# A change to a kernel

A Trainium2 kernel in raw Bass. Each change is traced through the code before it is run; then its result is given, and at the end why.

## The inputs

From the reference program:

~~~python
kernel_name = 'mk_perceiver_d1_seqx_r2_88ca54'
~~~

The reference program's inputs, by name, type and shape:

~~~text
x: float32 [8, 64, 512]
ctx_1024: float32 [8, 512, 512]
L0_xattn_w_cq: float32 [512]
L0_xattn_b_cq: float32 []
L0_xattn_w_c: float32 [512]
L0_xattn_b_c: float32 []
L0_xattn_w_q: float32 [512]
L0_xattn_b_q: float32 []
L0_xattn_W_l: float32 [512, 2048]
L0_xattn_b_l: float32 [512]
L0_attn_Wqkv_w: float32 [1536, 512]
L0_attn_Wqkv_b: float32 [1536]
L0_attn_conv_w: float32 [512, 512, 3]
L0_attn_conv_b: float32 [512]
L0_attn_out_w: float32 [512, 512]
L0_attn_out_b: float32 [512]
L0_ffn_gate_w: float32 [14, 512]
L0_ffn_w1: float32 [14, 512, 1024]
L0_ffn_b1: float32 [14, 1024]
L0_ffn_w2: float32 [14, 1024, 512]
L0_ffn_b2: float32 [14, 512]
~~~

## The kernel

This version passes the check below. Parts that the changes do not touch are left out, as marked.

~~~python
from contextlib import ExitStack
import concourse.bass as bass
from concourse import mybir
F32 = mybir.dt.float32
F32R = mybir.dt.float32r
I32 = mybir.dt.int32
U32 = mybir.dt.uint32
BF16 = mybir.dt.bfloat16
ALU = mybir.AluOpType
ACT = mybir.ActivationFunctionType
AX = mybir.AxisListType
P = 128
B, S = 8, 64
D = 512
Q = 512
KT = D // P
N = B * S
NT = N // P
H, DH = 16, 32
HR = P // DH
E, F = 14, 1024
FT = F // P
MAX_BLOCKS = E + (2 * N - 1) // P + 1
OVER = MAX_BLOCKS - E
EPS = 1e-5
MASKED = -1e30
CLIP = 100.0
# ... lines 28 to 31 left out
def perceiver_kernel(nc, t, out):
    ctx = ExitStack()
    with ctx:
        def sb(name, shape, dt=F32):
            return ctx.enter_context(nc.sbuf_tensor(name, shape, dt))
        def overlaid(name, rounded_name, shape):
            with nc.sbuf_tensor(name, shape, F32) as plain:
                pass
# ... lines 40 to 50 stand in the diff
        ident_bf = sb("ident_bf", [P, P], BF16)
# ... lines 52 to 59 stand in the diff
        gate = sb("gate", [P, KT, E])
        bl_row = sb("bl_row", [P, D]); ob_row = sb("ob_row", [P, D])
        b2_sb = sb("b2_sb", [E, D])
        x_res = sb("x_res", [P, NT, D])
        cn = sb("cn", [P, NT, D])
# ... lines 65 to 71 left out
        conv = w1_tiles[:, 0:3 * KT, :]
        wo = w1_tiles[:, 3 * KT:4 * KT, :]
        wqkv = sb("wqkv", [P, KT, 3 * D])
        A1, w1_hi = overlaid("A1", "w1_hi", [P, 2 * 2 * KT * Q])
        w1_hi = w1_hi[:, :].rearrange("p (u n) -> p u n", u=2)
        ctxT = A1[:, 0:2 * KT * Q].rearrange("p (j k q) -> p j k q", j=2, k=KT)
        ctxN = A1[:, 2 * KT * Q:].rearrange("p (j k d) -> p j k d", j=2, k=KT)
        qT = A1[:, 0:2048].rearrange("p (k n) -> p k n", k=KT)
# ... lines 80 to 86 stand in the diff
        ccT = A2[:, 4096:6144].rearrange("p (k n) -> p k n", k=KT)
# ... lines 88 to 92 left out
        xg = A2[:, 0:1024].rearrange("p (u d) -> p u d", u=2)
        hpre = A2[:, 2048:3072]
        hT = A2[:, 3072:5120].rearrange("p (u f n) -> p u f n", u=2, f=FT)
        ysb = A2[:, 5120:6144].rearrange("p (u d) -> p u d", u=2)
# ... lines 97 to 102 stand in the diff
        msum = sb("msum", [P, NT])
# ... lines 104 to 106 left out
        lg = sb("lg", [P, NT, E]); lgc = sb("lgc", [P, NT, E]); lneg = sb("lneg", [P, NT]); top2 = sb("top2", [P, NT, 2])
# ... lines 108 to 129 stand in the diff
        ctxT_in, ctxN_in = sem("ctxT_in"), sem("ctxN_in")
        wl_in = [sem(f"wl_in{i}") for i in range(4)]
        w1_in, w2_in, b1_in = ([sem(f"{w}_in{u}") for u in range(2)] for w in ("w1", "w2", "b1"))
        consts, pool_step = sem("consts"), sem("pool_step")
        dve_step, act_step = sem("dve_step"), sem("act_step")
        normed = sem("normed")
        cT_psum, cT_ready, cw_ready = sem("cT_psum"), sem("cT_ready"), sem("cw_ready")
        s_psum, nmax_ready, exp_done, r_psum = map(sem, ("s_psum", "nmax_ready", "exp_done", "r_psum"))
        aT_psum, aT_ready, cq_psum, c2q_ready = map(sem, ("aT_psum", "aT_ready", "cq_psum", "c2q_ready"))
        c2qT_psum, c2qT_ready, cc_ready = map(sem, ("c2qT_psum", "c2qT_ready", "cc_ready"))
        m_ready, mT_psum, msub_ready, mexp_done = map(sem, ("m_ready", "mT_psum", "msub_ready", "mexp_done"))
        mn_ready, mn_psum, batt_ready, q2c_psum = map(sem, ("mn_ready", "mn_psum", "batt_ready", "q2c_psum"))
        cqT_ready, z_psum, pads_ready = sem("cqT_ready"), sem("z_psum"), sem("pads_ready")
        v_ready, fill_taken = sem("v_ready"), sem("fill_taken")
        filled = sem("filled")
        vx_in = [sem(f"vx_in{n}") for n in range(NT)]
# ... lines 146 to 159 stand in the diff
        y_taken = sem("y_taken")
        y_free = [sem(f"y_free{u}") for u in range(2)]
        y_gathered = [sem(f"y_gathered{n}") for n in range(NT)]
        final_ready, out_stored = sem("final_ready"), sem("out_stored")
        block = ctx.enter_context(nc.Block())
        def tile(n):
            return slice(n * P, (n + 1) * P)
        def turn_bank(l, n):
            return TB if l == 2 else TR if n % 2 == 0 else MI
        BEFORE = [("qk", 0, f) for f in range(0, 2 * KT, 2)]
# ... lines 170 to 179 left out
        FILLS = BEFORE + [f for slots in SLOTS for f in slots
# ... lines 181 to 187 left out
        def _(sp):
# ... lines 189 to 216 left out
            sp.dma_start(wqkv[:, :, :], t["wqkvT"].rearrange("(k p) n -> p k n", p=P)).then_inc(wqkv_in, 16)
            load_ctxN(3)
            sp.dma_start(conv, t["convT"].rearrange("(k p) n -> p k n", p=P)).then_inc(conv_in, 16)
            sp.dma_start(wo, t["woT"].rearrange("(k p) n -> p k n", p=P)).then_inc(wo_in, 16)
            sp.wait_ge(z_psum, NT)
# ... lines 222 to 224 left out
            for n in range(NT):
                sp.wait_ge(v_ready, n + 1)
                for j in range(2):
# ... lines 228 to 250 stand in the diff
                                 t["w1"][bass.ds(e, 1)].rearrange("o (k p) f -> p (o k) f", p=P)) \
                        .then_inc(w1_in[u], 16)
            for n in range(NT):
                sp.wait_ge(final_ready, n + 1)
                sp.dma_start(out[tile(n), :], got[:, n, 0, :]).then_inc(out_stored, 16)
            sp.wait_ge(out_stored, 16 * NT)
        @block.scalar
        def _(act):
# ... lines 259 to 290 left out
            def take(g):
                act.wait_ge(filled, g + 1)
                what, n = FILLS[g][0:2]
                bank = FB[g % 2]
                if what == "v":
                    nc.scalar.activation(vN[:, n, :], bank[:, :], ACT.Copy).then_inc(fill_taken, 1)
# ... lines 297 to 303 stand in the diff
                        f = FILLS[g][2] + i
# ... lines 305 to 322 left out
            def exp_logits(n):
                act.wait_ge(top_ready, n + 1)
                nc.scalar.activation(lg[:, n, :], lgc[:, n, :], ACT.Exp, bias=lneg[:, n:n + 1],
                                     accum_out=lsum[:, n:n + 1]).then_inc(lexp_done, 1)
                nc.scalar.activation(top2[:, n, :], top[:, n, 0:2], ACT.Exp, bias=lneg[:, n:n + 1]) \
                    .then_inc(lexp_done, 1)
            for g in range(len(BEFORE)):
                take(g)
            for m in range(2 * NT):
# ... lines 332 to 336 left out
                for what in SLOTS[m][1:]:
                    if what in FILLS:
# ... lines 339 to 347 stand in the diff
                for f in range(FT):
                    if f == 0:
                        act.wait_ge(b1_in[u], loaded)
                    ins = nc.scalar.activation(hT[:, u, f, :], HT[f // 4][:, tile(f % 4)], ACT.Gelu,
                                               bias=b1_sb[:, u, f:f + 1])
# ... lines 353 to 359 stand in the diff
                for k in range(KT):
# ... lines 361 to 365 left out
            pairs = pair_count(act)
            gelu(0, 0, 16)
            with act.Fori(1, pairs) as i:
                for u in range(2):
# ... lines 370 to 380 left out
                    act.dma_start(b1_sb[:, u, :], t["b1T"][bass.ds(e, 1)].rearrange("o p f -> p (o f)")) \
# ... lines 382 to 396 stand in the diff
            nc.gpsimd.affine_select(out=before[:, :], in_=before[:, :], pattern=[[1, P]], compare_op=ALU.is_gt,
                                    fill=0.0, base=0, channel_multiplier=-1).then_inc(consts, 1)
            for j in range(2):
                pool.wait_ge(consts, 2 + j)
                v = causal[S * j:S * (j + 1), :]
                nc.gpsimd.affine_select(out=v, in_=v, pattern=[[-1, S]], compare_op=ALU.is_ge, fill=MASKED,
# ... lines 403 to 414 stand in the diff
                                        hrec[:, m % 2, :].unsqueeze(2).to_broadcast([P, H, S]),
                                        ALU.mult).then_inc(pr_ready, 1)
            pool.wait_ge(z_psum, NT)
# ... lines 418 to 458 stand in the diff
        def _(dve):
            step = [0]
            def link(ins):
                step[0] += 1
                ins.then_inc(dve_step, 1)
                dve.wait_ge(dve_step, step[0])
            def norm(n):
                link(nc.vector.bn_stats(st[:, n, :], x_res[:, n, :]))
                link(nc.vector.bn_aggr(mv[:, n, :], st[:, n, :]))
# ... lines 468 to 477 stand in the diff
            for n in range(NT):
                norm(n)
# ... lines 480 to 488 stand in the diff
                for k in range(KT):
                    nc.vector.tensor_scalar(cwT[:, k, tile(n)], cT[:, k, tile(n)], wcq[:, k:k + 1], wq[:, k:k + 1],
                                            ALU.mult, ALU.add).then_inc(cw_ready, 1)
            for n in range(NT):
                dve.wait_ge(normed, NT)
                nc.vector.tensor_tensor(x_res[:, n, :], x_res[:, n, :], bl_row[:, :], ALU.add).then_inc(dve_step, 1)
# ... lines 495 to 568 left out
            def choose(n):
                dve.wait_ge(lg_psum, n + 1)
                nc.vector.tensor_copy(lgc[:, n, :], LG).then_inc(lg_taken, 1)
                dve.wait_ge(lg_taken, n + 1)
                link(nc.vector.max(top[:, n, :], lgc[:, n, :]))
                nc.vector.tensor_scalar(lneg[:, n:n + 1], top[:, n, 0:1], -1.0, None, ALU.mult).then_inc(top_ready, 1)
                link(nc.vector.max_index(topi[:, n, :], top[:, n, :], lgc[:, n, :]))
                link(nc.vector.tensor_copy(topf[:, n, :], topi[:, n, 0:2]))
# ... lines 577 to 582 stand in the diff
                    finish(0)
                sums(m)
                if m < NT:
                    dve.wait_ge(normed, 2 * NT)
# ... lines 587 to 589 left out
            finish(1)
# ... lines 591 to 628 stand in the diff
                                         .to_broadcast([P, NT, 2]), ALU.mult))
            link(nc.vector.tensor_reduce(wsum[:, :], top2[:, :, :], AX.X, ALU.add))
            link(nc.vector.tensor_scalar(wsum[:, :], wsum[:, :], 1e-10, None, ALU.max))
            link(nc.vector.reciprocal(wsum[:, :], wsum[:, :]))
            link(nc.vector.tensor_tensor(wk[:, :, :], top2[:, :, :], wsum[:, :].unsqueeze(2)
                                         .to_broadcast([P, NT, 2]), ALU.mult))
# ... lines 635 to 657 stand in the diff
            nc.vector.tensor_copy(wselT[:, :, :], pb[7][0:E, :].rearrange("e (t n) -> e t n", t=NT)) \
                .then_inc(y_taken, 1)
            for n in range(NT):
                dve.wait_ge(b2_psum, n + 1)
                nc.vector.tensor_tensor(base[:, n, :], pb[n][:, :], cn[:, n, :], ALU.add).then_inc(base_ready, 1)
            def take_xT(b, u):
                dve.wait_ge(xT_psum, b + 1)
# ... lines 665 to 677 left out
            def take_y(b, u, turn):
                dve.wait_ge(y_psum, b + 1)
# ... lines 680 to 685 stand in the diff
            take_h(1, 1)
            with dve.Fori(1, pairs) as i:
                for u in range(2):
                    take_xT(2 * i + u, u)
                    split_lo(2 * i + u, u)
# ... lines 691 to 706 stand in the diff
            def transposes(bank, src):
                for k in range(KT):
                    ins = nc.tensor.transpose(bank[:, tile(k)], src[:, tile(k)], ident[:, :])
                return ins
            def turn_normed(l):
                for n in range(NT):
                    pe.wait_ge(normed, NT * l + n + 1)
                    if n >= 2 or l:
                        pe.wait_ge(cT_ready, NT * l + n - 1 if n >= 2 else NT * l)
                    transposes(turn_bank(l, n), cn[:, n, :]).then_inc(cT_psum, 1)
# ... lines 717 to 778 left out
            for n in range(NT):
                for k in range(KT):
                    at = Q2C + k * B + 2 * n
# ... lines 782 to 787 left out
            def fill(slot):
                if slot is None:
                    return
                what, n = slot[0:2]
# ... lines 792 to 826 left out
            def scores(m, half):
                n = m % NT
                if half == 0:
                    if m:
                        pe.wait_ge(sub_ready, m)
                    if m >= NT:
                        last = ("conv", n, KT - 1)
                    else:
                        last = BEFORE[-1] if n < 2 else ("qk", 1, 6)
# ... lines 836 to 841 left out
                for c in range(KT):
                    for b in range(2):
                        r = 2 * half + b
                        for j in range(2):
                            rows = slice(DH * r, DH * (r + 1))
                            cols = slice(n * P + S * j, n * P + S * (j + 1))
                            at = 2 * P * half + S * c
# ... lines 849 to 860 left out
            def outputs(m, w):
                n, u = m % NT, m % 2
                if w == 0:
                    pe.wait_ge(pT_ready, 2 * m + 2)
                    if m:
                        pe.wait_ge(o_ready, 2 * m)
                    if m < NT:
                        pe.wait_ge(vx_in[n], 32)
                else:
                    pe.wait_ge(o_psum, 2 * m + 1)
                for r in range(HR):
                    for hp in range(2):
                        h = HR * (2 * hp + w) + r
                        for j in range(2):
                            v = vN if w == j else vX
                            at = 2 * P * w + P * hp + S * j
                            ins = mm(PO[DH * r:DH * (r + 1), at:at + S],
                                     v[S * w:S * (w + 1), n, DH * h:DH * (h + 1)],
                                     prT[S * w:S * (w + 1), u, 4 * (r % 2) + 2 * (r // 2) + hp, S * j:S * (j + 1)],
                                     start=True, stop=True)
                ins.then_inc(o_psum, 1)
            def out_project(n):
# ... lines 883 to 890 left out
                for k in range(KT):
                    ins = mm(FB[g % 2][:, :], cT[:, k, tile(n)], wo[:, k, :], start=(k == 0), stop=(k == KT - 1))
                ins.then_inc(out_psum, 1)
# ... lines 894 to 906 stand in the diff
                scores(m, 0)
# ... lines 908 to 916 left out
                if m:
                    outputs(m - 1, 1)
# ... lines 919 to 942 stand in the diff
            ins.then_inc(wselT_psum, 1)
# ... lines 944 to 951 stand in the diff
            def hidden(b, u):
# ... lines 953 to 957 left out
                for k in range(KT):
                    pe.wait_ge(lo_ready, KT * b + k + 1)
                    for c in range(2):
                        at = slice(k * F + c * 512, k * F + (c + 1) * 512)
                        mm(HP[u][c][:, :], xr[:, 0, u, k, :], w1_hi[:, u, at], start=(k == 0), stop=False)
                        mm(HP[u][c][:, :], xr[:, 0, u, k, :], w1_lo[:, u, at], start=False, stop=False)
                        ins = mm(HP[u][c][:, :], xr[:, 1, u, k, :], w1_hi[:, u, at], start=False,
                                 stop=(k == KT - 1))
# ... lines 966 to 971 stand in the diff
                    ins = nc.tensor.transpose(HT[f // 4][:, tile(f % 4)], hpre[:, tile(f)], ident[:, :])
                ins.then_inc(hT_psum, 1)
            def output(b, u, loaded):
                pe.wait_ge(gelu_done, b + 1)
                pe.wait_ge(w2_in[u], loaded)
                pe.wait_ge(y_taken, b + 1)
# ... lines 978 to 980 left out
            pairs = pair_count(pe)
# ... lines 982 to 992 left out
# ... lines 993 to 999 stand in the diff
# ... lines 1000 to 1032 left out
~~~

## The check

Each version is built for the chip and then run in the instruction-level simulator with its race detector on. The run must end, and the outputs must be finite and agree with the reference within bounds. A version can fail by a data race, a semaphore race, a deadlock, NaN or inf, wrong values, a read of memory that it has not written, or a refusal by the build. The simulator fills memory that was never written with NaN and refuses most reads of bytes that still belong to an earlier tile.

## Change 1, to the kernel above

~~~diff
--- before.py
+++ after.py
@@ -40,11 +40,10 @@
             return plain, sb(rounded_name, shape, F32R)
         def sem(name):
             return ctx.enter_context(nc.semaphore(name))
-        h_dram = nc.dram_tensor("h_dram", [N, D], F32).ap()
-        token_of_slot = nc.dram_tensor("token_of_slot", [MAX_BLOCKS * P, 1], I32).ap()
-        y_dram = nc.dram_tensor("y_dram", [MAX_BLOCKS * P, D], F32).ap()
+        rows_dram = nc.dram_tensor("rows_dram", [MAX_BLOCKS * P, D], F32).ap()
         ident = sb("ident", [P, P])
-        ones = sb("ones", [P, P])
+        ones = sb("ones", [P, E])
+        ones_bf = sb("ones_bf", [P, P], BF16); before_bf = sb("before_bf", [P, P], BF16)
         before = sb("before", [P, P])
         expert_row_i = sb("expert_row_i", [P, E], I32); over_row_i = sb("over_row_i", [P, OVER], I32)
         causal = sb("causal", [P, S])
@@ -52,8 +51,7 @@
         causal_bf = sb("causal_bf", [P, 8, S], BF16)
         expert_row = sb("expert_row", [P, E])
         over_row = sb("over_row", [P, OVER])
-        token_id = sb("token_id", [P, NT], I32)
-        zeros_i = sb("zeros_i", [P, MAX_BLOCKS], I32)
+        slot_row = sb("slot_row", [P, 2 * P])
         wcq = sb("wcq", [P, KT]); wq = sb("wq", [P, KT]); wc = sb("wc", [P, KT])
         scal = sb("scal", [P, 3]); bsum = sb("bsum", [P, 1])
         qkv_b = sb("qkv_b", [P, 3 * KT]); conv_b = sb("conv_b", [P, KT])
@@ -80,7 +78,10 @@
         kT = A1[:, 2048:4096].rearrange("p (k n) -> p k n", k=KT)
         vN = A1[:, 4096:6144].rearrange("p (t n) -> p t n", t=NT)
         vX = A1[:, 6144:8192].rearrange("p (t n) -> p t n", t=NT)
-        got = A1[:, 0:2 * NT * D].rearrange("p (t c d) -> p t c d", t=NT, c=2)
+        wqkv_flat = wqkv[:, :, :].rearrange("p k n -> p (k n)")
+        got = wqkv_flat[:, 0:2 * NT * D].rearrange("p (t c d) -> p t c d", t=NT, c=2)
+        last_w = wqkv_flat[:, 4096:5120].rearrange("p (t s) -> p t s", t=NT)
+        last_wT = wqkv_flat[:, 5120:6144].rearrange("p (u t n) -> p u t n", u=2, t=NT)
         A2 = sb("A2", [P, 3 * KT * N + KT * B * (S + 2)])
         cwT = A2[:, 0:2048].rearrange("p (k n) -> p k n", k=KT)
         c2qT = A2[:, 2048:4096].rearrange("p (k n) -> p k n", k=KT)
@@ -97,6 +98,7 @@
         base = A2[:, 6144:8192].rearrange("p (t d) -> p t d", t=NT)
         att = sb("att", [P, Q]); zero_rows = att
         attT = sb("attT", [P, KT, P]); c2q = sb("c2q", [P, D])
+        slot_row_i = c2q[:, 0:2 * P].bitcast(I32); last_w2 = c2q[:, 2 * P:4 * P]
         st = sb("st", [P, NT, 6]); mv = sb("mv", [P, NT, 2])
         sd = sb("sd", [P, NT]); rstd = sb("rstd", [P, NT])
         nmax = sb("nmax", [P, NT]); asum = sb("asum", [P, NT]); arec = sb("arec", [P, NT])
@@ -108,22 +110,25 @@
         lsum = sb("lsum", [P, NT])
         top = sb("top", [P, NT, 8]); topi = sb("topi", [P, NT, 8], U32); topf = sb("topf", [P, NT, 2])
         wsum = sb("wsum", [P, NT]); wk = sb("wk", [P, NT, 2])
-        oh = sb("oh", [P, 2, NT, E]); sel = sb("sel", [P, NT, E]); wsel = sb("wsel", [P, NT, E])
+        oh = sb("oh", [P, 2, NT, E]); wsel = sb("wsel", [P, NT, E])
         wtmp = sb("wtmp", [P, NT, E]); wselT = sb("wselT", [E, NT, P])
-        pos = sb("pos", [P, NT, E]); cnt = sb("cnt", [P, E]); nb = sb("nb", [P, E])
-        nbt = sb("nbt", [P, E]); incl = sb("incl", [P, E]); start_over = sb("start_over", [P, E])
-        far = sb("far", [P, NT, E]); slot = sb("slot", [P, NT, E]); near = sb("near", [P, E])
+        sel = sb("sel", [P, NT, E], BF16); sel_before = sb("sel_before", [P, NT, E], BF16)
+        limit = sb("limit", [P, E]); offset = sb("offset", [P, E]); more = sb("more", [P, NT, E])
+        made = sb("made", [P, NT, E]); shift = sb("shift", [P, E]); far = sb("far", [P, E]); cnt = sb("cnt", [P, 2 * E])
+        slot = sb("slot", [P, E])
+        slot_c = sb("slot_c", [P, 2, E]); key = sb("key", [P, NT, E]); base_slot = sb("base_slot", [P, 1])
         slot_k = sb("slot_k", [P, 2, NT]); slot_i = sb("slot_i", [P, 2, NT], I32)
-        bm1 = sb("bm1", [P, OVER, E]); bm2 = sb("bm2", [P, OVER, E])
+        rel = sb("rel", [P, 2, NT]); early = sb("early", [P, 2, NT]); wgot = sb("wgot", [P, 2, NT])
+        bm = wqkv_flat[:, 4096:4096 + OVER * NT * E].rearrange("p (o t e) -> p o t e", o=OVER, t=NT)
         blk_f = sb("blk_f", [P, MAX_BLOCKS]); blk_i = sb("blk_i", [P, MAX_BLOCKS], I32)
         np_f = sb("np_f", [P, 4]); np_s = sb("np_s", [P, 2]); pairs_i = sb("pairs_i", [P, 2], I32)
-        b1_sb = sb("b1_sb", [P, 2, FT]); tok_sb = sb("tok_sb", [P, 2], I32)
+        b1_sb = sb("b1_sb", [P, 2, FT])
         banks = ctx.enter_context(nc.psum_tensor("banks", [P, 8, 512], F32))
         pb = [banks[:, i, :] for i in range(8)]
         Z = pb[0:4]
         SC, TR, CQ, MI = pb[4:8]
         FB, PT, TB, PS, PO = pb[0:2], pb[2:4], pb[4], banks[:, 5:7, :], pb[7]
-        LG = pb[4][:, 0:E]
+        LG = pb[6][:, 0:E]
         CNT = pb[5]
         HP, HT, XT, YP = (pb[0:2], pb[2:4]), pb[4:6], pb[6], pb[7]
         x_in, wqkv_in, conv_in, wo_in, params_in = map(sem, ("x_in", "wqkv_in", "conv_in", "wo_in", "params_in"))
@@ -146,14 +151,17 @@
         half_scored, sc_psum, sub_ready, pexp_done = map(sem, ("half_scored", "sc_psum", "sub_ready", "pexp_done"))
         hrec_ready, pr_ready, pT_psum, pT_ready = map(sem, ("hrec_ready", "pr_ready", "pT_psum", "pT_ready"))
         o_psum, o_ready, out_psum, out_taken = map(sem, ("o_psum", "o_ready", "out_psum", "out_taken"))
-        h_stored, lg_psum, lg_taken, lexp_done = map(sem, ("h_stored", "lg_psum", "lg_taken", "lexp_done"))
+        lg_psum, lg_taken, lexp_done = map(sem, ("lg_psum", "lg_taken", "lexp_done"))
         top_ready = sem("top_ready")
+        before_ready, last_psum, last_taken = sem("before_ready"), sem("last_psum"), sem("last_taken")
+        count_taken = sem("count_taken")
+        lastT_psum, last_ready, slot_row_made = sem("lastT_psum"), sem("last_ready"), sem("slot_row_made")
         sel_ready, count_psum, wsel_ready, wselT_psum = map(sem, ("sel_ready", "count_psum", "wsel_ready", "wselT_psum"))
         b2_psum, base_ready = sem("b2_psum"), sem("base_ready")
-        slots_ready, blocks_ready, zeroed, scattered = map(sem, ("slots_ready", "blocks_ready", "zeroed", "scattered"))
-        zero_made, y_zeroed = sem("zero_made"), sem("y_zeroed")
-        tok_in, tok_turn = sem("tok_in"), sem("tok_turn")
-        x_gathered = [sem(f"x_gathered{u}") for u in range(2)]
+        slots_ready, blocks_ready, scattered = map(sem, ("slots_ready", "blocks_ready", "scattered"))
+        zero_made, rows_zeroed = sem("zero_made"), sem("rows_zeroed")
+        gather_turn = sem("gather_turn")
+        xg_in = [sem(f"xg_in{u}") for u in range(2)]
         hi_ready, lo_ready, xT_hi = sem("hi_ready"), sem("lo_ready"), sem("xT_hi")
         xT_psum, xT_ready, h_psum, hpre_ready = map(sem, ("xT_psum", "xT_ready", "h_psum", "hpre_ready"))
         hT_psum, gelu_done, y_psum = map(sem, ("hT_psum", "gelu_done", "y_psum"))
@@ -228,23 +236,25 @@
                     sp.dma_start(vX[S * (1 - j):S * (2 - j), n, :], vN[S * j:S * (j + 1), n, :]) \
                         .then_inc(vx_in[n], 16)
             sp.wait_ge(zero_made, 1)
-            for b in range(E, MAX_BLOCKS):
-                sp.dma_start(y_dram[b * P:(b + 1) * P, :], zero_rows[:, :]).then_inc(y_zeroed, 16)
+            sp.dma_start(rows_dram.rearrange("(b p) d -> p b d", p=P),
+                         zero_rows[:, :].unsqueeze(1).to_broadcast([P, MAX_BLOCKS, D])).then_inc(rows_zeroed, 16)
             for u in range(2):
                 if u == 0:
                     sp.wait_ge(filled, len(FILLS))
                 else:
-                    for n in range(NT):
-                        sp.wait_ge(normed, 2 * NT + n + 1)
-                        sp.dma_start(h_dram[tile(n), :], cn[:, n, :]).then_inc(h_stored, 16)
                     sp.wait_ge(out_psum, NT)
                 sp.dma_start(w1[:, u, :].rearrange("p (k f) -> p k f", k=KT),
                              t["w1"][u].rearrange("(k p) f -> p k f", p=P)).then_inc(w1_in[u], 16)
                 sp.dma_start(b1_sb[:, u, :], t["b1T"][u]).then_inc(b1_in[u], 16)
-            sp.wait_ge(y_zeroed, 16 * OVER)
+            sp.wait_ge(scattered, 16 * 2 * NT)
+            for u in range(2):
+                sp.dma_start(xg[:, u, :], rows_dram[u * P:(u + 1) * P, :]).then_inc(xg_in[u], 16)
             pairs = pair_count(sp)
             with sp.Fori(1, pairs) as i:
                 for u in range(2):
+                    sp.wait_ge(xT_psum, 2 * i + u - 1)
+                    sp.dma_start(xg[:, u, :], rows_dram.rearrange("(b p) d -> b p d", p=P)[bass.ds(2 * i + u, 1)]
+                                 .rearrange("o p d -> p (o d)")).then_inc(xg_in[u], 16)
                     e = expert_of(sp, 2 * i + u)
                     sp.wait_ge(h_psum, 2 * i + u - 1)
                     sp.dma_start(w1[:, u, :].rearrange("p (k f) -> p k f", k=KT),
@@ -297,7 +307,7 @@
                     act.wait_ge(fill_taken, g + 1)
                     act.sem_inc(v_ready, 1)
                     return
-                for i in range(4 if what == "conv" else 2):
+                for i in range(KT if what == "conv" else 2):
                     if what == "conv":
                         dst, src, bias = qT[:, i, tile(n)], bank[:, tile(i)], conv_b[:, i:i + 1]
                     else:
@@ -339,9 +349,9 @@
                         take(FILLS.index(what))
             copy_cT(2, 0)
             copy_prT(2 * NT - 1)
-            exp_logits(0)
             for n in range(1, NT):
                 copy_cT(2, n)
+            for n in range(NT):
                 exp_logits(n)
             def gelu(b, u, loaded):
                 act.wait_ge(hT_psum, b + 1)
@@ -353,7 +363,7 @@
                 ins.then_inc(gelu_done, 1)
             def store_y(b, u):
                 act.wait_ge(y_taken, b + 2)
-                act.dma_start(y_dram.rearrange("(b p) d -> b p d", p=P)[bass.ds(b, 1)]
+                act.dma_start(rows_dram.rearrange("(b p) d -> b p d", p=P)[bass.ds(b, 1)]
                               .rearrange("o p d -> p (o d)"), ysb[:, u, :]).then_inc(y_free[u], 16)
             def split_hi(b, u, loaded):
                 act.wait_ge(w1_in[u], loaded)
@@ -382,15 +392,12 @@
                         .then_inc(b1_in[u], 16)
             last = act.value_load(pairs_i[0:1, 1:2], min_val=E // 2 - 1, max_val=MAX_BLOCKS // 2 - 1)
             gelu(2 * last + 1, 1, 16 * last + 16)
-            store_y(2 * last, 0)
-            store_y(2 * last + 1, 1)
         @block.gpsimd
         def _(pool):
             nc.gpsimd.memset(ident[:, :], 0.0).then_inc(pool_step, 1)
             nc.gpsimd.memset(before[:, :], 1.0).then_inc(pool_step, 1)
             nc.gpsimd.memset(causal[:, :], 0.0).then_inc(pool_step, 1)
-            nc.gpsimd.memset(zeros_i[:, :], 0).then_inc(pool_step, 1)
-            pool.wait_ge(pool_step, 4)
+            pool.wait_ge(pool_step, 3)
             nc.gpsimd.affine_select(out=ident[:, :], in_=ident[:, :], pattern=[[-1, P]], compare_op=ALU.not_equal,
                                     fill=1.0, base=0, channel_multiplier=1).then_inc(consts, 1)
             pool.wait_ge(consts, 1)
@@ -403,12 +410,11 @@
                                         base=0, channel_multiplier=1).then_inc(consts, 1)
             pool.wait_ge(consts, 4)
             nc.gpsimd.memset(ones[:, :], 1.0).then_inc(consts, 1)
+            nc.gpsimd.memset(ones_bf[:, :], 1.0).then_inc(consts, 1)
             nc.gpsimd.memset(batt[:, :, :], 0.0).then_inc(consts, 1)
-            nc.gpsimd.iota(token_id[:, :], pattern=[[P, NT]], base=0, channel_multiplier=1).then_inc(consts, 1)
             nc.gpsimd.iota(expert_row_i[:, :], pattern=[[1, E]], base=0, channel_multiplier=0).then_inc(consts, 1)
             pool.wait_ge(consts, CONSTS - 1)
-            nc.gpsimd.iota(over_row_i[:, :], pattern=[[1, OVER]], base=0, channel_multiplier=0).then_inc(consts, 1)
-            pool.dma_start(token_of_slot.rearrange("(p b) o -> p (b o)", p=P), zeros_i[:, :]).then_inc(zeroed, 16)
+            nc.gpsimd.iota(over_row_i[:, :], pattern=[[1, OVER]], base=1, channel_multiplier=0).then_inc(consts, 1)
             def norm_probabilities(m):
                 pool.wait_ge(hrec_ready, m + 1)
                 nc.gpsimd.tensor_tensor(prb[:, m % 2], prb[:, m % 2],
@@ -418,41 +424,24 @@
             for side in (0, S + 1):
                 nc.gpsimd.memset(oT[:, :, :, side:side + 1], 0.0).then_inc(pads_ready, 1)
             nc.gpsimd.memset(zero_rows[:, :], 0.0).then_inc(zero_made, 1)
+            nc.gpsimd.iota(slot_row_i, pattern=[[1, 2 * P]], base=0, channel_multiplier=0).then_inc(slot_row_made, 1)
             for m in range(2 * NT):
                 norm_probabilities(m)
-            pool.wait_ge(slots_ready, 1)
-            pool.wait_ge(zeroed, 16)
-            for c in range(2):
-                for n in range(NT):
-                    pool.indirect_dma_start(token_of_slot, bass.IndirectOffsetOnAxis(ap=slot_i[:, c, n:n + 1], axis=0),
-                                            token_id[:, n:n + 1], None).then_inc(scattered, 16)
+            pool.wait_ge(rows_zeroed, 16)
+            for n in range(NT):
+                pool.wait_ge(slots_ready, n + 1)
+                for c in range(2):
+                    pool.indirect_dma_start(rows_dram, bass.IndirectOffsetOnAxis(ap=slot_i[:, c, n:n + 1], axis=0),
+                                            cn[:, n, :], None).then_inc(scattered, 16)
             for u in range(2):
                 nc.gpsimd.memset(ysb[:, u, :], 0.0).then_inc(y_free[u], 16)
             pairs = pair_count(pool)
-            def gather_x(b, u):
-                pool.dma_start(tok_sb[:, u:u + 1], token_of_slot.rearrange("(b p) o -> b p o", p=P)[
-                    b if isinstance(b, int) else bass.ds(b, 1)].rearrange(
-                    "p o -> p o" if isinstance(b, int) else "a p o -> p (a o)")).then_inc(tok_in, 16)
-                pool.wait_ge(tok_in, 16 * b + 16)
-                pool.sem_inc(tok_turn, 1)
-                pool.indirect_dma_start(xg[:, u, :], None, h_dram,
-                                        bass.IndirectOffsetOnAxis(ap=tok_sb[:, u:u + 1], axis=0)) \
-                    .then_inc(x_gathered[u], 16)
-            pool.wait_ge(scattered, 16 * 2 * NT)
-            pool.wait_ge(h_stored, 16 * NT)
             for u in range(2):
-                gather_x(u, u)
-            with pool.Fori(1, pairs) as i:
-                for u in range(2):
-                    pool.wait_ge(xT_psum, 2 * i + u - 1)
-                    pool.sem_inc(tok_turn, 1)
-                    gather_x(2 * i + u, u)
-            for u in range(2):
-                pool.wait_ge(y_free[u], 16 * pairs + 16)
-                pool.sem_inc(tok_turn, 1)
+                pool.wait_ge(y_free[u], 16 * pairs)
+                pool.sem_inc(gather_turn, 1)
             for n in range(NT):
                 for c in range(2):
-                    pool.indirect_dma_start(got[:, n, c, :], None, y_dram,
+                    pool.indirect_dma_start(got[:, n, c, :], None, rows_dram,
                                             bass.IndirectOffsetOnAxis(ap=slot_i[:, c, n:n + 1], axis=0)) \
                         .then_inc(y_gathered[n], 16)
         @block.vector
@@ -468,10 +457,12 @@
                 var, r, h = mv[:, n, 1:2], rstd[:, n:n + 1], sd[:, n:n + 1]
                 link(nc.vector.tensor_scalar(var, var, EPS, None, ALU.add))
                 link(nc.vector.tensor_scalar(r.bitcast(I32), var.bitcast(I32), -0.5, 1597463007.0, ALU.mult, ALU.add))
+                scale = 1.0
                 for _ in range(3):
                     link(nc.vector.tensor_scalar(h, r, r, var, ALU.mult, ALU.mult))
-                    link(nc.vector.tensor_scalar(h, h, -0.5, 1.5, ALU.mult, ALU.add))
-                    link(nc.vector.tensor_scalar(r, r, h, None, ALU.mult))
+                    link(nc.vector.scalar_tensor_tensor(r, h, 3.0 * scale * scale, r, ALU.subtract, ALU.mult))
+                    scale = -2.0 * scale ** 3
+                link(nc.vector.tensor_scalar(r, r, 1.0 / scale, None, ALU.mult))
                 nc.vector.tensor_scalar(cn[:, n, :], x_res[:, n, :], mv[:, n, 0:1], r,
                                         ALU.subtract, ALU.mult).then_inc(normed, 1)
             dve.wait_ge(x_in, 16)
@@ -480,9 +471,12 @@
             dve.wait_ge(params_in, 16 * PARAMS)
             dve.wait_ge(consts, CONSTS)
             link(nc.vector.tensor_copy(ident_bf[:, :], ident[:, :]))
+            link(nc.vector.tensor_copy(before_bf[:, :], before[:, :]))
             link(nc.vector.tensor_copy(causal_bf[:, :, :], causal[:, :].unsqueeze(1).to_broadcast([P, 8, S])))
             link(nc.vector.tensor_copy(expert_row[:, :], expert_row_i[:, :]))
             link(nc.vector.tensor_copy(over_row[:, :], over_row_i[:, :]))
+            link(nc.vector.tensor_scalar(offset[:, :], expert_row[:, :], float(P), None, ALU.mult))
+            link(nc.vector.memset(limit[:, :], float(P)))
             link(nc.vector.tensor_reduce(bsum[:, :], scal[:, :], AX.X, ALU.add))
             for n in range(NT):
                 dve.wait_ge(cT_ready, n + 1)
@@ -577,6 +571,40 @@
                 for c in range(2):
                     link(nc.vector.tensor_scalar(oh[:, c, n, :], every, topf[:, n, c:c + 1], None, ALU.is_equal))
                 nc.vector.tensor_tensor(sel[:, n, :], oh[:, 0, n, :], oh[:, 1, n, :], ALU.add).then_inc(sel_ready, 1)
+                if n + 1 < NT:
+                    dve.wait_ge(sel_ready, n + 1)
+                    if n == 0:
+                        ins = nc.vector.tensor_copy(sel_before[:, 1, :], sel[:, 0, :])
+                    else:
+                        ins = nc.vector.tensor_tensor(sel_before[:, n + 1, :], sel_before[:, n, :], sel[:, n, :],
+                                                      ALU.add)
+                    ins.then_inc(before_ready, 1)
+                    dve.wait_ge(before_ready, n + 1)
+            def place(n):
+                dve.wait_ge(count_psum, n + 1)
+                nc.vector.tensor_copy(cnt[:, :], CNT[:, 0:2 * E]).then_inc(count_taken, 1)
+                dve.wait_ge(count_taken, n + 1)
+                pos, upto = cnt[:, 0:E], cnt[:, E:2 * E]
+                link(nc.vector.tensor_tensor(more[:, n, :], upto, limit[:, :], ALU.is_gt))
+                link(nc.vector.tensor_tensor_scan(made[:, n, :], ones[:, :], more[:, n, :],
+                                                  made[:, n - 1, E - 1:E] if n else 0.0, ALU.mult, ALU.add))
+                link(nc.vector.scalar_tensor_tensor(shift[:, :], made[:, n, :], float(P), limit[:, :],
+                                                    ALU.mult, ALU.subtract))
+                link(nc.vector.scalar_tensor_tensor(shift[:, :], shift[:, :], float(P * (E - 1)), offset[:, :],
+                                                    ALU.add, ALU.subtract))
+                link(nc.vector.tensor_tensor(far[:, :], pos, limit[:, :], ALU.is_ge))
+                link(nc.vector.tensor_tensor(far[:, :], far[:, :], shift[:, :], ALU.mult))
+                link(nc.vector.tensor_tensor(slot[:, :], pos, offset[:, :], ALU.add))
+                link(nc.vector.tensor_tensor(slot[:, :], slot[:, :], far[:, :], ALU.add))
+                link(nc.vector.tensor_tensor(slot_c[:, :, :], oh[:, :, n, :],
+                                             slot[:, :].unsqueeze(1).to_broadcast([P, 2, E]), ALU.mult))
+                link(nc.vector.tensor_reduce(slot_k[:, :, n], slot_c[:, :, :], AX.X, ALU.add))
+                nc.vector.tensor_copy(slot_i[:, :, n], slot_k[:, :, n]).then_inc(slots_ready, 1)
+                if n + 1 < NT:
+                    link(nc.vector.tensor_tensor(shift[:, :], shift[:, :], more[:, n, :], ALU.mult))
+                    link(nc.vector.tensor_tensor(offset[:, :], offset[:, :], shift[:, :], ALU.add))
+                    link(nc.vector.scalar_tensor_tensor(limit[:, :], more[:, n, :], float(P), limit[:, :],
+                                                        ALU.mult, ALU.add))
             for m in range(2 * NT):
                 softmax(m)
                 if m == 2 * NT - 1:
@@ -591,38 +619,20 @@
             choose(0)
             take_out(2 * NT - 1)
             finish(2)
+            place(0)
             choose(1)
             finish(3)
             choose(2)
+            place(1)
             choose(3)
+            place(2)
+            place(3)
             def split_lo(b, u):
                 for k in range(KT):
                     dve.wait_ge(hi_ready, KT * b + k + 1)
                     part = slice(k * F, (k + 1) * F)
                     nc.vector.tensor_tensor(w1_lo[:, u, part], w1[:, u, part], w1_hi[:, u, part].bitcast(F32),
                                             ALU.subtract).then_inc(lo_ready, 1)
-            dve.wait_ge(count_psum, 1)
-            link(nc.vector.tensor_copy(pos[:, :, :], CNT[:, 0:NT * E].rearrange("p (t e) -> p t e", e=E)))
-            link(nc.vector.tensor_copy(cnt[:, :], CNT[:, NT * E:NT * E + E]))
-            link(nc.vector.tensor_scalar(nb[:, :], cnt[:, :], float(P), None, ALU.is_gt))
-            for c in range(2, NT):
-                link(nc.vector.tensor_scalar(nbt[:, :], cnt[:, :], float(P * c), None, ALU.is_gt))
-                link(nc.vector.tensor_tensor(nb[:, :], nb[:, :], nbt[:, :], ALU.add))
-            link(nc.vector.tensor_tensor_scan(incl[:, :], ones[:, 0:E], nb[:, :], 0.0, ALU.mult, ALU.add))
-            link(nc.vector.tensor_tensor(start_over[:, :], incl[:, :], nb[:, :], ALU.subtract))
-            link(nc.vector.tensor_scalar(near[:, :], expert_row[:, :], float(P), None, ALU.mult))
-            link(nc.vector.tensor_scalar(nbt[:, :], start_over[:, :], float(P), float(P * (E - 1)), ALU.mult, ALU.add))
-            link(nc.vector.tensor_tensor(nbt[:, :], nbt[:, :], near[:, :], ALU.subtract))
-            link(nc.vector.tensor_scalar(far[:, :, :], pos[:, :, :], float(P), None, ALU.is_ge))
-            link(nc.vector.tensor_tensor(far[:, :, :], far[:, :, :], nbt[:, :].unsqueeze(1)
-                                         .to_broadcast([P, NT, E]), ALU.mult))
-            link(nc.vector.tensor_tensor(slot[:, :, :], pos[:, :, :], near[:, :].unsqueeze(1)
-                                         .to_broadcast([P, NT, E]), ALU.add))
-            link(nc.vector.tensor_tensor(slot[:, :, :], slot[:, :, :], far[:, :, :], ALU.add))
-            for c in range(2):
-                link(nc.vector.tensor_tensor(wtmp[:, :, :], oh[:, c], slot[:, :, :], ALU.mult))
-                link(nc.vector.tensor_reduce(slot_k[:, c, :], wtmp[:, :, :], AX.X, ALU.add))
-            nc.vector.tensor_copy(slot_i[:, :, :], slot_k[:, :, :]).then_inc(slots_ready, 1)
             dve.wait_ge(lexp_done, 2 * NT)
             link(nc.vector.reciprocal(lsum[:, :], lsum[:, :]))
             link(nc.vector.tensor_tensor(top2[:, :, :], top2[:, :, :], lsum[:, :].unsqueeze(2)
@@ -635,23 +645,37 @@
             link(nc.vector.tensor_tensor(wtmp[:, :, :], oh[:, 0], wk[:, :, 0:1].to_broadcast([P, NT, E]), ALU.mult))
             link(nc.vector.tensor_tensor(wsel[:, :, :], oh[:, 1], wk[:, :, 1:2].to_broadcast([P, NT, E]), ALU.mult))
             nc.vector.tensor_tensor(wsel[:, :, :], wsel[:, :, :], wtmp[:, :, :], ALU.add).then_inc(wsel_ready, 1)
-            js = over_row[:, :].unsqueeze(2).to_broadcast([P, OVER, E])
-            link(nc.vector.tensor_tensor(bm1[:, :, :], js, start_over[:, :].unsqueeze(1)
-                                         .to_broadcast([P, OVER, E]), ALU.is_ge))
-            link(nc.vector.tensor_tensor(bm2[:, :, :], js, incl[:, :].unsqueeze(1)
-                                         .to_broadcast([P, OVER, E]), ALU.is_lt))
-            link(nc.vector.tensor_tensor(bm1[:, :, :], bm1[:, :, :], bm2[:, :, :], ALU.mult))
-            link(nc.vector.tensor_tensor(bm1[:, :, :], bm1[:, :, :], expert_row[:, :].unsqueeze(1)
-                                         .to_broadcast([P, OVER, E]), ALU.mult))
+            link(nc.vector.tensor_tensor(key[:, :, :], made[:, :, :], more[:, :, :], ALU.mult))
+            for n in range(NT):
+                link(nc.vector.tensor_tensor(bm[:, :, n, :], over_row[:, :].unsqueeze(2).to_broadcast([P, OVER, E]),
+                                             key[:, n, :].unsqueeze(1).to_broadcast([P, OVER, E]), ALU.is_equal))
+                link(nc.vector.tensor_tensor(bm[:, :, n, :], bm[:, :, n, :], expert_row[:, :].unsqueeze(1)
+                                             .to_broadcast([P, OVER, E]), ALU.mult))
             link(nc.vector.tensor_copy(blk_f[:, 0:E], expert_row[:, :]))
-            link(nc.vector.tensor_reduce(blk_f[:, E:MAX_BLOCKS], bm1[:, :, :], AX.X, ALU.add))
+            link(nc.vector.tensor_reduce(blk_f[:, E:MAX_BLOCKS], bm.rearrange("p o t e -> p o (t e)"), AX.X, ALU.add))
             link(nc.vector.tensor_copy(blk_i[:, :], blk_f[:, :]))
             for c in range(4):
-                link(nc.vector.tensor_scalar(np_f[:, c:c + 1], incl[:, E - 1:E], 2.0 * c, None, ALU.is_gt))
+                link(nc.vector.tensor_scalar(np_f[:, c:c + 1], made[:, NT - 1, E - 1:E], 2.0 * c, None, ALU.is_gt))
             link(nc.vector.tensor_reduce(np_s[:, 0:1], np_f[:, :], AX.X, ALU.add))
             link(nc.vector.tensor_scalar(np_s[:, 1:2], np_s[:, 0:1], float(E // 2 - 1), None, ALU.add))
             link(nc.vector.tensor_scalar(np_s[:, 0:1], np_s[:, 0:1], float(E // 2), None, ALU.add))
             nc.vector.tensor_copy(pairs_i[:, :], np_s[:, :]).then_inc(blocks_ready, 1)
+            link(nc.vector.tensor_scalar(base_slot[:, :], np_s[:, 1:2], 2.0 * P, None, ALU.mult))
+            link(nc.vector.tensor_scalar(rel[:, :, :], slot_k[:, :, :], base_slot[:, 0:1], None, ALU.subtract))
+            link(nc.vector.tensor_scalar(early[:, :, :], rel[:, :, :], 0.0, None, ALU.is_lt))
+            link(nc.vector.tensor_tensor(wgot[:, :, :], early[:, :, :], wk[:, :, :].rearrange("p t c -> p c t"),
+                                         ALU.mult))
+            dve.wait_ge(slot_row_made, 1)
+            link(nc.vector.tensor_copy(slot_row[:, :], slot_row_i))
+            for n in range(NT):
+                link(nc.vector.tensor_scalar(last_w[:, n, :], slot_row[:, :], rel[:, 0, n:n + 1], wk[:, n, 0:1],
+                                             ALU.is_equal, ALU.mult))
+                link(nc.vector.tensor_scalar(last_w2[:, :], slot_row[:, :], rel[:, 1, n:n + 1], wk[:, n, 1:2],
+                                             ALU.is_equal, ALU.mult))
+                ins = nc.vector.tensor_tensor(last_w[:, n, :], last_w[:, n, :], last_w2[:, :], ALU.add)
+                if n < NT - 1:
+                    link(ins)
+            ins.then_inc(last_ready, 1)
             for u in range(2):
                 split_lo(u, u)
             dve.wait_ge(wselT_psum, 1)
@@ -680,6 +704,9 @@
                 dve.wait_ge(y_free[u], 16 * turn)
                 nc.vector.tensor_copy(ysb[:, u, :], YP[:, :]).then_inc(y_taken, 1)
             pairs = pair_count(dve)
+            dve.wait_ge(lastT_psum, 1)
+            nc.vector.tensor_copy(last_wT.rearrange("p u t n -> p (u t n)"),
+                                  banks[:, 4:6, :].rearrange("p b n -> p (b n)")).then_inc(last_taken, 1)
             take_xT(0, 0)
             take_h(0, 0)
             take_xT(1, 1)
@@ -691,16 +718,21 @@
                     take_y(2 * i + u - 2, u, i)
                     take_h(2 * i + u, u)
             last = dve.value_load(pairs_i[0:1, 1:2], min_val=E // 2 - 1, max_val=MAX_BLOCKS // 2 - 1)
-            for u in range(2):
-                take_y(2 * last + u, u, last + 1)
-            for n in range(NT):
-                y0, y1 = got[:, n, 0, :], got[:, n, 1, :]
+            take_y(2 * last, 0, last + 1)
+            def add_gathered(n):
                 dve.wait_ge(y_gathered[n], 32)
-                link(nc.vector.tensor_scalar(y0, y0, wk[:, n, 0:1], None, ALU.mult))
-                link(nc.vector.scalar_tensor_tensor(y0, y1, wk[:, n, 1:2], y0, ALU.mult, ALU.add))
-                link(nc.vector.tensor_tensor(y0, y0, base[:, n, :], ALU.add))
-                link(nc.vector.tensor_scalar(y0, y0, CLIP, -CLIP, ALU.min, ALU.max))
-                nc.vector.tensor_tensor(y0, y0, x_res[:, n, :], ALU.add).then_inc(final_ready, 1)
+                for c in range(2):
+                    link(nc.vector.scalar_tensor_tensor(base[:, n, :], got[:, n, c, :], wgot[:, c, n:n + 1],
+                                                        base[:, n, :], ALU.mult, ALU.add))
+            for n in range(NT):
+                add_gathered(n)
+            take_y(2 * last + 1, 1, last + 1)
+            for n in range(NT):
+                y = got[:, n, 0, :]
+                dve.wait_ge(last_psum, n + 1)
+                link(nc.vector.tensor_tensor(y, pb[n][:, :], base[:, n, :], ALU.add))
+                link(nc.vector.tensor_scalar(y, y, CLIP, -CLIP, ALU.min, ALU.max))
+                nc.vector.tensor_tensor(y, y, x_res[:, n, :], ALU.add).then_inc(final_ready, 1)
         @block.tensor
         def _(pe):
             mm = nc.tensor.matmul
@@ -894,13 +926,26 @@
             def turn_gate(n):
                 pe.wait_ge(normed, 2 * NT + n + 1)
                 if n:
-                    pe.wait_ge(lg_taken, n)
+                    pe.wait_ge(cT_ready, 2 * NT + n)
                 transposes(TB, cn[:, n, :]).then_inc(cT_psum, 1)
             def gate_logits(n):
                 pe.wait_ge(cT_ready, 2 * NT + n + 1)
+                if n:
+                    pe.wait_ge(lg_taken, n)
                 for k in range(KT):
                     ins = mm(LG, cT[:, k, tile(n)], gate[:, k, :], start=(k == 0), stop=(k == KT - 1))
                 ins.then_inc(lg_psum, 1)
+            def counts(n):
+                pe.wait_ge(sel_ready, n + 1)
+                if n:
+                    pe.wait_ge(before_ready, n)
+                    pe.wait_ge(count_taken, n)
+                for i, own in enumerate((before_bf, ones_bf)):
+                    at = i * E
+                    if n:
+                        mm(CNT[:, at:at + E], ones_bf[:, :], sel_before[:, n, :], start=True, stop=False)
+                    ins = mm(CNT[:, at:at + E], own[:, :], sel[:, n, :], start=(n == 0), stop=True)
+                ins.then_inc(count_psum, 1)
             for what in BEFORE:
                 fill(what)
             for m in range(2 * NT):
@@ -919,24 +964,21 @@
             last = 2 * NT - 1
             turn_gate(0)
             values(last)
+            gate_logits(0)
             out_project(2)
-            gate_logits(0)
+            outputs(last, 0)
             turn_gate(1)
-            outputs(last, 0)
+            outputs(last, 1)
             gate_logits(1)
-            outputs(last, 1)
+            counts(0)
             out_project(3)
             turn_gate(2)
+            counts(1)
             gate_logits(2)
             turn_gate(3)
             gate_logits(3)
-            for n in range(NT + 1):
-                at = n * E
-                for m in range(min(n + 1, NT)):
-                    pe.wait_ge(sel_ready, m + 1)
-                    ins = mm(CNT[:, at:at + E], (before if m == n else ones)[:, :], sel[:, m, :],
-                             start=(m == 0), stop=(m == min(n, NT - 1)))
-            ins.then_inc(count_psum, 1)
+            counts(2)
+            counts(3)
             pe.wait_ge(wsel_ready, 1)
             for n in range(NT):
                 ins = nc.tensor.transpose(pb[7][0:E, tile(n)], wsel[:, n, :], ident[:, :])
@@ -944,8 +986,13 @@
             pe.wait_ge(y_taken, 1)
             for n in range(NT):
                 mm(pb[n][:, :], wselT[:, n, :], b2_sb[:, :], start=True, stop=True).then_inc(b2_psum, 1)
-            def turn_x(b, u, gathered):
-                pe.wait_ge(x_gathered[u], gathered)
+            pe.wait_ge(last_ready, 1)
+            for u in range(2):
+                for n in range(NT):
+                    ins = nc.tensor.transpose(pb[4 + u][:, tile(n)], last_w[:, n, tile(u)], ident[:, :])
+            ins.then_inc(lastT_psum, 1)
+            def turn_x(b, u, loaded):
+                pe.wait_ge(xg_in[u], loaded)
                 if not isinstance(b, int) or b:
                     pe.wait_ge(xT_ready, b)
                 transposes(XT, xg[:, u, :]).then_inc(xT_psum, 1)
@@ -966,6 +1013,8 @@
                 ins.then_inc(h_psum, 1)
             def turn_hidden(b):
                 pe.wait_ge(hpre_ready, 2 * b + 2)
+                if isinstance(b, int):
+                    pe.wait_ge(last_taken, 1)
                 if not isinstance(b, int):
                     pe.wait_ge(gelu_done, b)
                 for f in range(FT):
@@ -993,7 +1042,16 @@
             last = pe.value_load(pairs_i[0:1, 1:2], min_val=E // 2 - 1, max_val=MAX_BLOCKS // 2 - 1)
             output(2 * last, 0, 16 * last + 16)
             turn_hidden(2 * last + 1)
+            def add_last(u):
+                for n in range(NT):
+                    ins = mm(pb[n][:, :], last_wT[:, u, n, :], ysb[:, u, :], start=(u == 0), stop=(u == 1))
+                    if u:
+                        ins.then_inc(last_psum, 1)
+            pe.wait_ge(y_taken, 2 * last + 2)
+            add_last(0)
             output(2 * last + 1, 1, 16 * last + 16)
+            pe.wait_ge(y_taken, 2 * last + 3)
+            add_last(1)
 _NAMES = ["x", "ctx", "ctxT", "wcqT", "wqT", "wcT", "b_cq", "b_c", "b_q", "wlT", "b_l", "wqkvT", "qkv_bT", "convT",
           "conv_bT", "woT", "out_b", "gateT", "w1", "b1T", "w2", "b2"]
 def kernel(x, ctx_1024, L0_xattn_w_cq, L0_xattn_b_cq, L0_xattn_w_c, L0_xattn_b_c, L0_xattn_w_q, L0_xattn_b_q,
~~~

### Trace

1. The diff in order.
- DRAM: `h_dram`, `token_of_slot` and `y_dram` become one `rows_dram` [2816, 512].
- SBUF: `ones` shrinks to [P, E]; `ones_bf`, `before_bf`, `slot_row` are added; `got`, `last_w`, `last_wT`, `bm` become views of `wqkv`; `slot_row_i` and `last_w2` become views of `c2q`.
- `LG` moves from bank 4 to bank 6.
- SP zeroes all rows and loads `xg`; ACT reorders `exp_logits` and drops the two last stores.
- Pool scatters `cn` rows and drops its waits on `scattered` and `h_stored`.
- DVE: a scaled Newton step in `norm`, running counts, `place(n)`, `last_w`, and a new tail.
- PE: `counts(n)`, transposes into banks 4 and 5, `add_last` into banks 0 to 3.

2. Constants on Pool. The old `consts` increments were 2 + 2 + ones, batt, token_id, expert_row, over_row = 9. The new ones are 2 + 2 + ones, ones_bf, batt, expert_row, over_row = 9, so `CONSTS` still fits. Three memsets match `pool_step` 3. `ones[:, :]` in the scan needs E columns and has them; any use in left-out lines is not visible.

3. `norm`. With r = s·r0, (s²h − 3s²)·s·r0 = −2s³(1.5 − 0.5h)r0, so the scale runs 1, −2, 16, −8192, and the last line divides it out. Each step is linked.

4. Views on `wqkv`, 6144 floats: `got` 0:4096, `last_w` 4096:5120, `last_wT` 5120:6144, `bm` 8·4·14 = 448 floats from 4096. Could PE still read weights there? The first writer, `bm`, follows `count_psum` of `counts(3)`, behind every qkv fill on PE, and the Trainium skill's TensorE page has matmuls start and end in program order. `bm` is reduced under `link` before `last_w` is written.

5. `c2q`. Pool writes the iota after `z_psum` NT, at the same point as `zero_rows` = `att`. The tile belongs to the cross-attention stage that feeds Z. DVE waits `slot_row_made` 1. The left-out lines show no later use, and none is assumed.

6. Bank 6 for `LG`. It lies in `PS` (banks 5 and 6). Can `softmax(7)` still be reading when `gate_logits(0)` writes? That matmul waits `cT_ready` 9, which needs `turn_gate(0)`, which waits `normed` 9 from `finish(0)`, issued after `softmax(7)` on DVE. Later logits wait `lg_taken` n. `turn_gate(n)` now waits `cT_ready` 8 + n, the ACT copy that empties bank 4. Bank 5 is free by the same chain for `counts(0)`, and later counts wait `count_taken` n. The PSUM page of the Trainium skill makes two engines in one bank and quadrant at once an error, so an order is needed, and these waits give it.

7. Accumulation in `CNT`. For n = 0 each of two groups is one matmul with start. For n = 1 the group at 0:14 finishes before the group at 14:28 starts, so the clearing of bits leaves finished data. Sums reach at most 4, exact in bf16. `sel_before[:, 1]` is written in `choose(0)`; index 0 is never read.

8. Order across PE and DVE at the end of attention. DVE: choose 0, take_out 7, finish 2, place 0, choose 1, finish 3, choose 2, place 1, choose 3, place 2, place 3. PE: logits 0, project 2, outputs, logits 1, counts 0, project 3, gate 2, counts 1, logits 2, gate 3, logits 3, counts 2, counts 3. Is there a cycle? `place(0)` needs `counts(0)`, which needs logits 1 (`lg_taken` 1 from choose 0) and outputs. `counts(1)` needs choose 1, which needs logits 1. `turn_gate(3)` needs finish 3, which needs project 3, already issued. `counts(3)` needs `count_taken` 3 from place 2. ACT copies before it does exponentials, and choose does not need them. No cycle appears.

9. `place` arithmetic. Limit starts at 128, offset at 128e. A chunk adds at most 128 per expert, so `more` covers one new block. A far slot is pos + offset + shift = pos − limit + 128(13 + made); made = 1 gives block 14. The next chunk has offset 128(13 + made) − limit and limit 256. `key` equals made at that expert, and `over_row` now starts at 1, so the block map agrees. `made` comes from totals through `ones_bf`, equal in every partition, so `base_slot` is too.

10. `rows_dram`. Zeroing is waited by Pool (`rows_zeroed` 16). Scatters follow `slots_ready` n + 1 and hit distinct rows. SP waits 128 on `scattered`. The loop load of block 2i + u waits `xT_psum` 2i + u − 1: at i = 1, u = 0 it is 1, the transpose of block 0. A store of block b depends on its own load through PE, DVE and `y_taken`. Pool lost its wait on `scattered`; are the gathers ordered after the scatters? `y_free` 16·pairs includes stores derived from `xg_in`, issued by SP after `scattered`. Closed transitively.

11. `y_free` counts: 16 from the memset plus 16 for each of pairs − 1 trips = 16·pairs. The Pool wait and `take_y(..., last + 1)` both match. Rows of the last pair hold h or zero, finite, and `wgot` is 0 there.

12. Tail. `y_taken` is 1 + number of takes: after `take_y(2 * last)` it is 2·last + 2, matching `add_last(0)`; the next take gives 2·last + 3. Banks 0 to 3 are empty: `turn_hidden(2 * last + 1)` waited `hpre_ready` for both halves. Can `add_gathered` before the last take block PE? Gathers need stores only through block 2·last − 1, whose takes lie in the loop. PE does not need the last take before its output. Each bank holds one group, start at u = 0 and stop at u = 1.

13. Transposed weights. `lastT_psum` follows the eight transposes; the DVE copy orders columns u, t, n as `last_wT` reads them; `turn_hidden(0)` waits `last_taken`, ahead of every later `turn_hidden` on PE. Partition is slot, column is token, as the product needs. All operands are fp32.

14. New SBUF sums to a few hundred bytes of growth, since `pos`, `bm1`, `bm2` and others leave; the full total cannot be formed.

15. Weighing: no fault was found. The riskiest access is the gather from `rows_dram` without a direct wait on `scattered`, closed by `pool.wait_ge(y_free[u], 16 * pairs)`. Left-out lines using `ones` or `wqkv` remain the residual doubt. The forecast is a pass.

Verdict before the run: it passes the check (chance of passing: 79 in 100).

### Result

The version passed the check.

## Why change 1 passed

A near version failed with a data race:

~~~text
PsumBankConflict: PSUM bank conflict (core 0): PE WRITE(banks) and the earlier DVE READ(banks) both use PSUM bank 5, partitions 0-31, and nothing orders them: the earlier instruction is DVE instruction #302 and engine PE is only synchronized with DVE instructions through #300.
Prior Instruction I-1275 : DVE TensorTensor wait:S[count_psum]>=2 out=[dt.float32@more_set+14:[[56, 128], [1, 14]]] in=[dt.float32@banks_set+2602:[[4096, 128], [1, 14]], dt.float32@limit_set:[[14, 128], [1, 14]]] op=AluOpType.is_gt  update:S[dve_step]++1
[cut]
~~~

From that version to this one:

~~~diff
--- before.py
+++ after.py
@@ -115,5 +115,6 @@
         sel = sb("sel", [P, NT, E], BF16); sel_before = sb("sel_before", [P, NT, E], BF16)
         limit = sb("limit", [P, E]); offset = sb("offset", [P, E]); more = sb("more", [P, NT, E])
-        made = sb("made", [P, NT, E]); shift = sb("shift", [P, E]); far = sb("far", [P, E]); slot = sb("slot", [P, E])
+        made = sb("made", [P, NT, E]); shift = sb("shift", [P, E]); far = sb("far", [P, E]); cnt = sb("cnt", [P, 2 * E])
+        slot = sb("slot", [P, E])
         slot_c = sb("slot_c", [P, 2, E]); key = sb("key", [P, NT, E]); base_slot = sb("base_slot", [P, 1])
         slot_k = sb("slot_k", [P, 2, NT]); slot_i = sb("slot_i", [P, 2, NT], I32)
@@ -154,4 +155,5 @@
         top_ready = sem("top_ready")
         before_ready, last_psum, last_taken = sem("before_ready"), sem("last_psum"), sem("last_taken")
+        count_taken = sem("count_taken")
         lastT_psum, last_ready, slot_row_made = sem("lastT_psum"), sem("last_ready"), sem("slot_row_made")
         sel_ready, count_psum, wsel_ready, wselT_psum = map(sem, ("sel_ready", "count_psum", "wsel_ready", "wselT_psum"))
@@ -581,5 +583,7 @@
             def place(n):
                 dve.wait_ge(count_psum, n + 1)
-                pos, upto = CNT[:, 2 * n * E:(2 * n + 1) * E], CNT[:, (2 * n + 1) * E:(2 * n + 2) * E]
+                nc.vector.tensor_copy(cnt[:, :], CNT[:, 0:2 * E]).then_inc(count_taken, 1)
+                dve.wait_ge(count_taken, n + 1)
+                pos, upto = cnt[:, 0:E], cnt[:, E:2 * E]
                 link(nc.vector.tensor_tensor(more[:, n, :], upto, limit[:, :], ALU.is_gt))
                 link(nc.vector.tensor_tensor_scan(made[:, n, :], ones[:, :], more[:, n, :],
@@ -936,6 +940,7 @@
                 if n:
                     pe.wait_ge(before_ready, n)
+                    pe.wait_ge(count_taken, n)
                 for i, own in enumerate((before_bf, ones_bf)):
-                    at = (2 * n + i) * E
+                    at = i * E
                     if n:
                         mm(CNT[:, at:at + E], ones_bf[:, :], sel_before[:, n, :], start=True, stop=False)
~~~

The easiest place to break was PSUM bank 5, `CNT`, which PE rewrites for each token tile while DVE is still placing the previous one. `counts(n)` now has `pe.wait_ge(count_taken, n)`. `place(n)` empties the bank in one copy, `nc.vector.tensor_copy(cnt[:, :], CNT[:, 0:2 * E]).then_inc(count_taken, 1)`, and all later arithmetic reads SBUF.

The near version read `CNT` directly. Its message shows DVE I-1275 waiting `count_psum` 2, so `place(1)`, reading offset 2602 = 5·512 + 42, the `upto` columns of n = 1. The PE write is not printed; it is likely `counts(2)`. That function waited only on `sel_ready` 3, raised in `choose(2)`, and `before_ready` 2, raised in `choose(1)`; DVE issues both before `place(1)`. This fits PE being synchronized only through #300, with the read at #302.

Separate columns did not help there. The rule, from the message and from the Trainium skill's PSUM page, counts bank and partitions, not bytes. In this version `counts(2)` waits `count_taken` 2, which the copy in `place(1)` raises, so that round's only DVE read of the bank comes first. Reusing columns 0 to 27 is ordered by the same wait.

On a chip. No chip run of this version is shown, and a pass in the simulator leaves that open.

The trace in hindsight. Step 6 decided it: "later counts wait `count_taken` n", with the bank-collision rule named. Step 8 showed that this wait closes no cycle. Step 15 ranked the `rows_dram` gather as the riskiest access, whereas the near run failed at bank 5, which step 6 had already closed.

Recounted: 9 `consts` increments, 22 blocks, 448 floats of `bm`, 128 on `scattered`, 16·pairs on `y_free`, 2·last + 2 on `y_taken`; SBUF grows by about 340 bytes per partition.

Steps 2, 5 and 15 left uses of `ones`, `c2q` and `wqkv` in unprinted lines open. Steps 6 and 11 lean on unprinted lines for `finish` raising `normed` 9 and for one store per loop trip. The pass settles these for the simulator only.

To carry over. When a PSUM result is split into rounds so that PE writes the next while DVE reads the last, check that each PE write is ordered behind the last DVE read of that bank and quadrant, for example by a wait, directly or through another engine, on an increment raised by that read or by later DVE compute, even when the columns differ; a semaphore raised earlier on DVE does not order it.
